# A change to a kernel

A Trainium2 kernel in raw Bass. Each change is traced through the code before it is run; then its result is given, and at the end why.

## The inputs

The reference program's inputs, by name, type and shape:

~~~text
x: float32 [3125, 256]
src: int32 [50000]
dst: int32 [50000]
edge_weight1: float32 [50000, 1]
L0_gnn_mW1: float32 [513, 256]
L0_gnn_mb1: float32 [256]
L0_gnn_ln_g: float32 [256]
L0_gnn_ln_b: float32 [256]
L0_gnn_mW2: float32 [256, 256]
L0_gnn_mb2: float32 [256]
L0_gnn_uW1: float32 [512, 256]
L0_gnn_ub1: float32 [256]
L0_gnn_uW2: float32 [256, 256]
L0_gnn_ub2: float32 [256]
L0_mix_Wqkv: float32 [1536, 256]
L0_mix_Wout: float32 [256, 512]
L0_mix_bout: float32 [256]
L0_ffn_gamma: float32 [256]
L0_ffn_beta: float32 [256]
L0_ffn_Wr: float32 [256, 8]
L0_ffn_br: float32 [8]
L0_ffn_W1: float32 [8, 256, 512]
L0_ffn_b1: float32 [8, 512]
L0_ffn_W2: float32 [8, 512, 256]
L0_ffn_b2: float32 [8, 256]
~~~

## The kernel

This version passes the check below. Parts that the changes do not touch are left out, as marked.

~~~python
import concourse.bass as bass
from concourse import mybir
from contextlib import ExitStack
# ... lines 4 to 9 stand in the diff
ALU = mybir.AluOpType
ACT = mybir.ActivationFunctionType
AX = mybir.AxisListType
# ... lines 13 to 15 left out
class Steps:
    def __init__(self, engine, semaphore):
        self.engine, self.semaphore, self.count, self.turns = engine, semaphore, 0, None
    def did(self, instruction):
        instruction.then_inc(self.semaphore, 1)
        self.count += 1
    def join(self):
        self.engine.wait_ge(self.semaphore, self.count if self.turns is None else self.turns + self.count)
# ... lines 24 to 28 left out
def gps_layer(nc, x, src, dst, edge_weight1, mW1, mb1, ln_g, ln_b, mW2, mb2, uW1, ub1, uW2, ub2,
              Wqkv, Wout, bout, gamma, beta, Wr, br, W1, b1, W2, b2, out):
    N, D = x.shape
    E = src.shape[0]
    NP = 125
    NB = N // NP
    EC = E // NP
    KD = D // 128
    G = 2
    UE = 128 * G
# ... lines 39 to 44 stand in the diff
    PLACES = RUNS * CHUNK
    UNIT_CHUNKS = UE // CHUNK
    UNITS = ((E + NB * GROUPS * (CHUNK - 1)) // CHUNK + NB * (UNIT_CHUNKS - 1)) // UNIT_CHUNKS
    TILES = UNITS * G
    CHUNKS = UNITS * UNIT_CHUNKS
    LOADS = 4
    LT = TILES // LOADS
# ... lines 52 to 55 left out
    NE, _, HID = W1.shape
    HC = HID // 128
    TOPK = 2
# ... lines 59 to 68 stand in the diff
    with ctx:
        def sem(name):
            return ctx.enter_context(nc.semaphore(name))
        base = (nc.sbuf_base + 31) // 32 * 32
        place, size_of, filled, cursor = {}, {}, {}, [base]
        def region(name, size):
            place[name], size_of[name], filled[name] = cursor[0], size, 0
            cursor[0] += (size + 31) // 32 * 32
# ... lines 77 to 83 stand in the diff
        def inside(name, shape, dt, owner):
            t = at(name, shape, dt, owner, filled[owner])
            filled[owner] += nbytes(shape, dt)
            assert filled[owner] <= size_of[owner], (owner, name, filled[owner])
            return t
        NODE = NB * D * 4
# ... lines 90 to 100 left out
        res = at("res_t", [128, NB, D], F32, "res")
        xn = at("xn_t", [128, NB, D], F32, "blocks")
        agg = at("agg_t", [128, NB, D], F32, "blocks")
        xnT = at("xnT_t", [128, NB, KD, 128], F32, "turned")
        src_hi = at("src_hi_t", [128, NB, D], F32R, "src_hi")
        src_lo = at("src_lo_t", [128, NB, D], F32R, "src_lo")
        recs = at("recs_t", [128, TILES, 4], F32, "edges")
        onehot = at("onehot_t", [128, NB, EC], F16, "turned")
        early = [0]
        def first_use(name, shape, dt, owner="blocks"):
            t = at(name, shape, dt, owner, early[0])
            early[0] += nbytes(shape, dt)
            return t
        src_i, dst_i = (first_use(n, [128, EC], I32) for n in ("src_i_t", "dst_i_t"))
        d2_f, src_f, row_f, place_f = (first_use(n, [128, EC], F32) for n in ("d2_f_t", "src_f_t", "row_f_t", "place_f_t"))
# ... lines 116 to 151 stand in the diff
        wout_nat = at("wout_nat_t", [128, KD, NQ], F32, "work", 28672)
        dst_stage = [at(f"dst_stage{i}", [128, D], F32, "work", 1024 * i) for i in range(2)]
        kv_sq = at("kv_sq_t", [128, 2 * NQ], F32, "work", 2048)
# ... lines 155 to 184 left out
        BATCH = 5
# ... lines 186 to 206 left out
        iota = s("iota", [128, 256])
        earlier = s("earlier", [128, 128])
# ... lines 209 to 230 left out
        wmean = at("wmean", [128, KD * 2 * HEADS], F32, "work", 15360)
        lb_bc = at("lb_bc_t", [128, KD, 128], F32, "work", 17408)
        shift = at("shift_t", [128, D], F32, "work", 18432)
# ... lines 234 to 239 stand in the diff
        fence = s("fence", [1, TURN])
        nw_t = s("nw_t", [128, 2, G])
# ... lines 242 to 282 left out
        def bank(b, n=512, rows=128, first=0):
            return ps[0:rows, b, first:first + n]
        edges_in, x_in, mw1_in, bw_in = sem("edges_in"), sem("x_in"), sem("mw1_in"), sem("bw_in")
        wmix_in, small_in, upd_w_in, uw1_in = sem("wmix_in"), sem("small_in"), sem("upd_w_in"), sem("uw1_in")
        zeros_out, recs_in = sem("zeros_out"), sem("recs_in")
        consts, fills, sort_consts = sem("consts"), sem("fills"), sem("sort_consts")
        dve_step, act_step, pool_step = sem("dve_step"), sem("act_step"), sem("pool_step")
# ... lines 290 to 301 stand in the diff
        kv_ps, sq_sb, v_sb, ss_ok, kvsd_ok, kn_ok, dots_ps = (sem(n) for n in (
            "kv_ps", "sq_sb", "v_sb", "ss_ok", "kvsd_ok", "kn_ok", "dots_ps"))
        wrg_ok, router_ps, logit0_ok, hpre_ps, mixed_ps, mixed_ok, hpre_sb = (sem(n) for n in (
            "wrg_ok", "router_ps", "logit0_ok", "hpre_ps", "mixed_ps", "mixed_ok", "hpre_sb"))
        wkv_centered, diag_ok, mixP_ps, mixP_sb, mixG_ps, mixG_sb = (sem(n) for n in (
            "wkv_centered", "diag_ok", "mixP_ps", "mixP_sb", "mixG_ps", "mixG_sb"))
        row_in = [sem(f"row_in{k}") for k in range(TURN)]
        hot_ready, hotT_ps, hotT_sb, pre_ps, pre_sb, msg1_sb, msg1n_sb = (sem(n) for n in (
            "hot_ready", "hotT_ps", "hotT_sb", "pre_ps", "pre_sb", "msg1_sb", "msg1n_sb"))
        hot_weight, rstd_ok, newton_step = sem("hot_weight"), sem("rstd_ok"), sem("newton_step")
        msg1T_ps, msg1T_sb, msg1T_lo_sb, w2_split, msg2_ps, msg2_sb, sum_ps, sum_sb = (sem(n) for n in (
            "msg1T_ps", "msg1T_sb", "msg1T_lo_sb", "w2_split", "msg2_ps", "msg2_sb", "sum_ps", "sum_sb"))
        aggT_ps, aggT_sb, hid_ps, hid_pre, hid_sb, upd_ps, x2_ok = (sem(n) for n in (
            "aggT_ps", "aggT_sb", "hid_ps", "hid_pre", "hid_sb", "upd_ps", "x2_ok"))
        var2_ok, sd2_ok, rstd2_ok, xm_ok, x2T_ps, x2T_sb, logit_ps = (sem(n) for n in (
            "var2_ok", "sd2_ok", "rstd2_ok", "xm_ok", "x2T_ps", "x2T_sb", "logit_ps"))
        gap_ok, exp_ok, hotk_ok, route_ps, tile_ok = (sem(n) for n in (
            "gap_ok", "exp_ok", "hotk_ok", "route_ps", "tile_ok"))
        token_ok, xm_out, total_in, list_ok, list_read, list_ps, rows_ok = (sem(n) for n in (
            "token_ok", "xm_out", "total_in", "list_ok", "list_read", "list_ps", "rows_ok"))
        w1_in, w2_in = sem("w1_in"), sem("w2_in")
        slot_in = [sem(f"slot_in{k}") for k in range(4)]
        added = [sem(f"added{i}") for i in range(2)]
        total_zero, gate_ok, sz_sb = sem("total_zero"), sem("gate_ok"), sem("sz_sb")
        sum_in, sum_ok = [sem(f"sum_in{g}") for g in range(5)], sem("sum_ok")
        sxT_ps, sxT_sb, sh_ps, sh_pre, sh_sb, shT_ps, shT_lead, shT_sb, sy_ps, sy_sb = (sem(n) for n in (
# ... lines 328 to 334 stand in the diff
        LAST = UNITS + 9
        PEEL = (UNITS // TURN - 1) * TURN
# ... lines 337 to 346 left out
        def after(engine, semaphore, count):
            if not isinstance(count, int) or count > 0:
                engine.wait_ge(semaphore, count)
# ... lines 350 to 379 left out
        def _(sp):
            sp.dma_start(src_i[0:NP, :], src.rearrange("(p c) -> p c", p=NP)).then_inc(src_in, 16)
            sp.dma_start(dst_i[0:NP, :], dst.rearrange("(p c) -> p c", p=NP)).then_inc(edges_in, 16)
            sp.dma_start(d2_f[0:NP, :], edge_weight1.rearrange("(p c) a -> p (c a)", p=NP)).then_inc(edges_in, 16)
# ... lines 384 to 390 stand in the diff
            sp.dma_start(bw[0:1, :], mb1.rearrange("(a n) -> a n", a=1)).then_inc(bw_in, 16)
            sp.dma_start(bw[1:2, :], mW1[2 * D:2 * D + 1, :]).then_inc(bw_in, 16)
            sp.dma_start(w2c_raw[:], mW2.rearrange("(k p) n -> p k n", p=128)).then_inc(small_in, 16)
            with nc.allow_non_contiguous_dma("vectors of 256 values, one value a partition"):
                for t, v in ((g_col, ln_g), (b_col, ln_b), (ub1_col, ub1), (gamma_col, gamma), (beta_col, beta)):
                    sp.dma_start(t[:], v.rearrange("(k p) -> p k", p=128)).then_inc(small_in, 16)
                sp.dma_start(mb2_bc[:], mb2.partition_broadcast(128)).then_inc(small_in, 16)
                sp.dma_start(wr_sb[:], Wr.rearrange("(k p) e -> p k e", p=128)).then_inc(small_in, 16)
                sp.dma_start(br_bc[:], br.partition_broadcast(128)).then_inc(small_in, 16)
            sp.dma_start(bias_bc[:], ub2.partition_broadcast(128)).then_inc(upd_w_in, 16)
            sp.dma_start(bout_bc[:], bout.partition_broadcast(128)).then_inc(upd_w_in, 16)
# ... lines 402 to 409 stand in the diff
                  .then_inc(recs_in, 16)
            sp.dma_start(flat(totals[1]).rearrange("p (a b) -> p a b", b=125),
                         zero_chunks[:, 0:125].unsqueeze(1).broadcast_to([128, N * D // 128 // 125, 125]))\
              .then_inc(total_zero, 16)
            for t in range(NB):
                sp.wait_ge(dst_sb, t + 1)
# ... lines 416 to 418 left out
            sp.wait_ge(mixG_sb, KD)
            sp.dma_start(uw1_sb[:], uW1.rearrange("(k p) n -> p k n", p=128)).then_inc(uw1_in, 16)
            sp.wait_ge(pre_ps, UNITS)
            for e in range(NE):
                sp.dma_start(w1_sb[:, e], W1[e].rearrange("(k p) h -> p k h", p=128)).then_inc(w1_in, 16)
            sp.dma_start(b1_bc[:].rearrange("p e h -> p (e h)"),
                         b1.rearrange("e h -> (e h)").partition_broadcast(128)).then_inc(w1_in, 16)
            sp.wait_ge(x2_ok, NB)
            for e in range(NE):
                sp.dma_start(w2_sb[:, e], W2[e].rearrange("(k p) n -> p k n", p=128)).then_inc(w2_in, 16)
            sp.dma_start(b2_bc[:].rearrange("p e n -> p (e n)"),
                         b2.rearrange("e n -> (e n)").partition_broadcast(128)).then_inc(w2_in, 16)
            sp.dma_start(totals[0][0:N].rearrange("(p t) d -> p t d", p=NP), res[0:NP]).then_inc(total_in, 16)
            for i in range(2):
                sp.wait_ge(added[i], 8 * SLOT_TILES)
            for g in range(5):
                F = slice(PART * g, PART * (g + 1))
                sp.dma_start(sum_a[:, F], flat(totals[0])[:, F]).then_inc(sum_in[g], 16)
            for g in range(5):
                F = slice(PART * g, PART * (g + 1))
                sp.wait_ge(sum_ok, g + 1)
                sp.dma_start(flat(out)[:, F], sum_a[:, F]).then_inc(stored, 16)
            sp.wait_ge(stored, 80)
        @block.gpsimd
        def _(pool):
            st = Steps(pool, pool_step)
            st.did(pool.iota(iota[:], [[1, 256]], channel_multiplier=0, allow_small_or_imprecise_dtypes=True))
            st.did(pool.memset(ident[:], 0.0))
# ... lines 447 to 452 stand in the diff
            pool.affine_select(out=earlier[:], in_=ones[:], compare_op=ALU.is_gt, fill=0.0, base=0,
                               pattern=[[1, 128]], channel_multiplier=-1).then_inc(consts, 1)
            st.did(pool.affine_select(out=bw_sel[:], in_=ones[0:2, :], compare_op=ALU.is_ge, fill=0.0, base=0,
                                      pattern=[[1, 128]], channel_multiplier=-NP))
            st.join()
            pool.affine_select(out=bw_sel[:], in_=bw_sel[:], compare_op=ALU.is_ge, fill=0.0, base=NP - 1,
                               pattern=[[-1, 128]], channel_multiplier=NP).then_inc(consts, 1)
            pool.memset(eps2_col[:], EPS * EPS).then_inc(consts, 1)
# ... lines 461 to 479 stand in the diff
                               pattern=[[0, GROUPS]], channel_multiplier=1).then_inc(sort_consts, 1)
            pool.iota(run_of[:], [[1, RUN_ROWS]], channel_multiplier=0,
# ... lines 482 to 490 stand in the diff
            for g in range(GROUPS):
                pool.wait_ge(sort_ok, g + 1)
                pool.wait_ge(chunk_ok, g + 1)
                for j in range(RUNS):
# ... lines 495 to 501 stand in the diff
            HALF = TURN // 2
            LATER = 3
# ... lines 504 to 538 left out
            pool.iota(token[:], [[0, TOPK], [1, NB]], base=1, channel_multiplier=NB,
                      allow_small_or_imprecise_dtypes=True).then_inc(token_ok, 1)
            pool.iota(spare_row[:], [[0, 1]], base=N + 1, channel_multiplier=1,
                      allow_small_or_imprecise_dtypes=True).then_inc(token_ok, 1)
# ... lines 543 to 564 left out
                fetch(n + AHEAD)
        @block.tensor
# ... lines 567 to 573 stand in the diff
                    m = turn(bank(4 - 2 * c + q // 4, 128, first=q % 4 * 128), wkv_nat[:, q, c * 128:c * 128 + 128], 128)
                m.then_inc(wT_ps, 1)
            for j in range(QC):
# ... lines 577 to 602 stand in the diff
                              group_d[0:NB + 1, :], start=True, stop=True).then_inc(prep_ps, 1)
                    pe.wait_ge(prep_ok, UNITS_LE_OK)
                    pe.matmul(bank(6, UNITS, rows=1), ones[0:NB, 0:1], unit_le[0:NB, :], start=True, stop=True)\
                      .then_inc(prep_ps, 1)
# ... lines 607 to 625 stand in the diff
            pe.wait_ge(wrg_ok, 1)
            for k in range(KD):
# ... lines 628 to 698 left out
                                  start=(j == 0), stop=(j == QC - 1))
                m.then_inc(mixG_ps, 1)
# ... lines 701 to 710 stand in the diff
            for c, blocks in enumerate(CH):
                t0, nb = blocks[0], len(blocks)
# ... lines 713 to 897 left out
        def stage_dst(act, t):
            act.wait_ge(tab_ps, t + 1)
            if t >= 2:
                act.wait_ge(dst_out[t % 2], 16 * (t // 2))
            act.activation(dst_stage[t % 2][0:NP, :], bank(4 + t % 2, D, rows=NP), ACT.Copy).then_inc(dst_sb, 1)
# ... lines 903 to 908 stand in the diff
            A(wkvT[:, 1, :], ps[:, 2:4, :].rearrange("p a n -> p (a n)"), ACT.Copy).then_inc(wT_sb, 1)
            act.wait_ge(wT_ps, 3)
            A(woutT[:].rearrange("p j n -> p (j n)"), ps[:, 0:2, :].rearrange("p a n -> p (a n)"), ACT.Copy)\
                .then_inc(wT_sb, 1)
            act.wait_ge(sort_consts, N_SORT)
            act.wait_ge(prep_ok, BOUNDS_OK)
# ... lines 915 to 931 stand in the diff
            for t in range(NB):
                act.wait_ge(xnT_ps, t + 1)
                A(xnT[:, t, :, 0:NP], bank(t % 2, KD * NP).rearrange("p (k n) -> p k n", k=KD), ACT.Copy)\
# ... lines 935 to 938 left out
            for t in range(NB):
# ... lines 940 to 943 left out
                A(kv_sq[0:NP, :], ps[0:NP, b:b + 2, :].rearrange("p a n -> p (a n)"), ACT.Square).then_inc(sq_sb, 1)
                if t >= 2:
                    act.wait_ge(dots_ps, t - 1)
                A(v_n[t % 2][0:NP, :], ps[0:NP, b + 1, :], ACT.Copy).then_inc(v_sb, 1)
                act.wait_ge(ss_ok, t + 1)
                A(kv_ss[0:NP, :], kv_ss[0:NP, :], ACT.Sqrt, bias=eps_col[0:NP, :], scale=1.0 / HD).then_inc(kvsd_ok, 1)
# ... lines 950 to 952 left out
            for c in range(KD):
                act.wait_ge(mixG_ps, c + 1)
                A(mixG[:, c, :], bank(2 + c, D), ACT.Copy, scale=1.0 / N).then_inc(mixG_sb, 1)
# ... lines 956 to 963 stand in the diff
                for f in range(KD):
                    m = A(xnT[:, blocks[0]:blocks[0] + len(blocks), f, 0:NP],
# ... lines 966 to 968 left out
            def edge_step(n, k):
                m_ = n - 6
                if here(m_, UNITS):
# ... lines 972 to 974 left out
                    A(msg1T_f[:, k % 2], bank(3 + k % 2, 128, first=SPLIT), ACT.Copy).then_inc(msg1T_sb, 1)
                m_ = n - 5
                kk = (k - 5) % TURN
                if here(m_, UNITS):
                    act.wait_ge(rstd_ok, m_ // 2 + 1 if isinstance(m_, int) else pairs + (k - 5) // 2 + 1)
                    after(act, msg1T_ps, m_ - 1)
                    for j in range(G):
                        m = A(msg1n[:, (k + 1) % 2, j, :], msg1[:, kk, j, :], ACT.Identity,
                              bias=nw_b[:, kk, j:j + 1], scale=nw_y[:, kk, j:j + 1])
# ... lines 984 to 999 left out
            pairs = 0
            for n in range(-1, TURN):
                edge_step(n, n % TURN)
            with act.Fori(1, UNITS // TURN - 1) as i:
                pairs = TURN // 2 * i
# ... lines 1005 to 1041 left out
            def slots_step(n, k):
                m_ = n - 3
                if here(m_, SLOT_TILES):
# ... lines 1045 to 1048 left out
                    A(slot_z[(k + 1) % 2][:], slot_y[(k + 1) % 2][:], ACT.Copy,
                      scale=gate_now[:, (k + 3) % 4:(k + 3) % 4 + 1]).then_inc(sz_sb, 1)
                m_ = n + 1
                if here(m_, SLOT_TILES):
                    act.wait_ge(sxT_ps, m_ + 1)
                    after(act, sh_ps, m_ - 1)
                    for c in range(KD):
                        m = A(slot_xT[(k + 1) % 2][:, c, :], bank(0, 128, first=c * 128), ACT.Identity,
                              bias=beta_col[:, c:c + 1], scale=gamma_col[:, c:c + 1])
# ... lines 1058 to 1081 left out
        def _(dve):
            st = Steps(dve, dve_step)
            def step(ins):
                st.did(ins)
# ... lines 1086 to 1091 stand in the diff
            step(dve.tensor_scalar(row_f[R], row_f[R], ROUND, None, ALU.add))
            step(dve.tensor_scalar(row_f[R], row_f[R], -ROUND, None, ALU.add))
# ... lines 1094 to 1104 stand in the diff
            step(dve.tensor_tensor_scan(cum_f[B], count_f[B], count_f[B], 0.0, ALU.add, ALU.bypass))
            by_group = lambda t: t[B].rearrange("p (g c) -> p g c", c=GC)
            step(dve.tensor_tensor(count_f[B], cum_f[B], count_f[B], ALU.subtract))
# ... lines 1108 to 1111 left out
            dve.tensor_copy(nw_t[B, 0, 0:1], group_k[B, 0:1]).then_inc(prep_ok, 1)
# ... lines 1113 to 1116 left out
            dve.tensor_copy(nw_t[B, 0, 0:1], unit_n[B]).then_inc(prep_ok, 1)
            step(dve.tensor_tensor_scan(first_k[B], group_k[B], group_k[B], 0.0, ALU.add, ALU.bypass))
            step(dve.tensor_tensor(first_k[B], first_k[B], group_k[B], ALU.subtract))
            step(dve.tensor_tensor(group_c[B], group_c[B], first_k[B], ALU.add))
# ... lines 1121 to 1128 stand in the diff
            dve.wait_ge(prep_ps, FIRST_PS)
            units = bank(6, 1, rows=NB + 1, first=EC)
            dve.scalar_tensor_tensor(group_d[C], units.broadcast_to([NB + 1, GROUPS]), float(UNIT_CHUNKS), group_c[C],
# ... lines 1132 to 1171 stand in the diff
            land(GROUPS - 1)
            dve.wait_ge(small_in, 16 * SMALL)
# ... lines 1174 to 1182 left out
            dve.memset(nw_t[:], 0.0).then_inc(wrg_ok, 1)
# ... lines 1184 to 1226 left out
            for t in range(NB):
# ... lines 1228 to 1239 left out
                dve.tensor_tensor(k_n[t % 2][R].rearrange("p (h d) -> p h d", d=HD),
                                  ps[R, b, :].rearrange("p (h d) -> p h d", d=HD),
                                  kv_rs[R].unsqueeze(2).broadcast_to([NP, HEADS, HD]), ALU.mult).then_inc(kn_ok, 1)
# ... lines 1243 to 1246 left out
            st.did(dve.tensor_copy(pair(k_n[0][0:HD, :])[:, :, 0:HD], pair(bank(6, rows=HD))[:, :, 0:HD]))
            st.did(dve.tensor_copy(pair(k_n[0][HD:128, :])[:, :, HD:128], pair(ps[HD:128, 6, :])[:, :, HD:128]))
# ... lines 1249 to 1254 stand in the diff
            blk = {}
            nw = Steps(dve, newton_step)
# ... lines 1257 to 1283 left out
            def edge_step(n, k, turn_rows):
# ... lines 1285 to 1290 left out
                if here(m_, UNITS):
                    after(dve, sum_ps, m_ - TURN + 1)
                    rows = recs[:, bass.ds(G * m_, G), 1:2]
# ... lines 1294 to 1443 left out
            for g in range(KT // BATCH):
                if g >= 2:
                    dve.wait_ge(list_read, g - 1)
                C = slice(BATCH * g, BATCH * g + BATCH)
                wide = lambda v, n: v[R, C].unsqueeze(2).broadcast_to([NP, BATCH, n])
# ... lines 1449 to 1527 left out
~~~

## The check

Each version is built for the chip and then run in the instruction-level simulator with its race detector on. The run must end, and the outputs must be finite and agree with the reference within bounds. A version can fail by a data race, a semaphore race, a deadlock, NaN or inf, wrong values, a read of memory that it has not written, or a refusal by the build. The simulator fills memory that was never written with NaN and refuses most reads of bytes that still belong to an earlier tile. The race detector takes semaphore waits and drains, with what follows from them, as order. Queue order serves between TensorE's matmuls and transposes, except in the row-tile case below; on another engine it does not order a compute instruction's write after an earlier compute instruction's read, whatever the distance. It also counts as data races, when nothing orders them, two engines on one PSUM bank and 32-partition quadrant, reads included; two matmuls from different row tiles of one tiling mode into one bank and quadrant; and two Pool instructions in which different Q7 cores both read or both write the same 16 partitions, the cores being counted from each operand's start partition. A wait on an engine's compute instruction covers its earlier compute instructions. Most reads of SBUF or PSUM bytes last written under another tensor's name are refused, padding included.

## Change 1, to the kernel above

~~~diff
--- before.py
+++ after.py
@@ -4,6 +4,7 @@
 F32 = mybir.dt.float32
 F32R = mybir.dt.float32r
 F16 = mybir.dt.float16
+BF16 = mybir.dt.bfloat16
 I32 = mybir.dt.int32
 U32 = mybir.dt.uint32
 U16 = mybir.dt.uint16
@@ -39,6 +40,9 @@
     TURN = 10
     CHUNK = 4
     GC = 25
+    GP = (GC + 1) // 2
+    FIELDS = 3
+    PIECES = 6
     GROUPS = EC // GC
     RUNS = -(-(NP * GC + NB * (CHUNK - 1)) // (CHUNK * 128))
     RUN_ROWS = 128 * RUNS
@@ -59,10 +63,10 @@
     SLOT_TILES = (TOPK * N + NE * 127) // 128
     KT = TOPK * NB
     HR = NP + 2
-    assert EC % GC == 0 and TILES % LOADS == 0 and LT <= 128 and CHUNK * RUN_ROWS <= 4096
+    assert EC % GC == 0 and TILES % LOADS == 0 and LT <= 128 and CHUNK * RUN_ROWS <= 4096 and NP + 2 <= 128
     assert NP * NB == N and NP * EC == E and SLOT_TILES % 2 == 0 and D == 256
     dst_table = nc.dram_tensor("dst_table", [N, D], F32).ap()
-    sorted_edges = nc.dram_tensor("sorted_edges", [2 * CHUNKS + GROUPS * RUN_ROWS, 4 * CHUNK], F32).ap()
+    sorted_edges = nc.dram_tensor("sorted_edges", [2 * CHUNKS + GROUPS * RUN_ROWS, FIELDS * CHUNK], F32).ap()
     xm_table = nc.dram_tensor("xm_table", [N, D], F32).ap()
     totals = [nc.dram_tensor(f"total{i}", [N + 128, D], F32).ap() for i in range(2)]
     ctx = ExitStack()
@@ -77,7 +81,7 @@
         def at(name, shape, dt, owner, byte=0):
             return nc.alloc_sbuf_tensor_at(name, shape, dt, offset=place[owner] + byte)
         def nbytes(shape, dt):
-            n = {F16: 2, U16: 2}.get(dt, 4)
+            n = {F16: 2, BF16: 2, U16: 2}.get(dt, 4)
             for k in shape[1:]:
                 n *= k
             return (n + 31) // 32 * 32
@@ -116,36 +120,47 @@
         place_i, place_j = (first_use(n, [128, EC], I32) for n in ("place_i_t", "place_j_t"))
         blk_h = first_use("blk_h_t", [128, EC], F16)
         run_of = first_use("run_of_t", [32, RUN_ROWS], F32)
-        reached = first_use("reached_t", [32, 2, RUN_ROWS], F32)
-        zero_chunks = first_use("zero_chunks_t", [128, CHUNKS * 4 * CHUNK // 128 // 8], F32)
+        reached_f = first_use("reached_f_t", [32, RUN_ROWS], F32)
+        reached = first_use("reached_t", [32, 2, RUN_ROWS], BF16)
+        zero_chunks = first_use("zero_chunks_t", [128, CHUNKS * FIELDS * CHUNK // 128 // 8], F32)
         assert early[0] <= NODE
         early[0] = 20000
         count_f, cum_f = (first_use(n, [32, EC], F32, "turned") for n in ("count_f_t", "cum_f_t"))
-        from_f = first_use("from_f_t", [32, EC], F32R, "turned")
+        from_f = first_use("from_f_t", [32, EC], F32, "turned")
+        from_i, from_j = (at(n, [32, EC], I32, "work", 8256 + 1600 * i) for i, n in enumerate(("from_i_t", "from_j_t")))
+        from_h = at("from_h_t", [32, 2, EC], F16, "work", 11456)
         group_n, group_k, group_o, group_d, group_c, first_k = (
             first_use(n, [32, GROUPS], F32, "turned")
             for n in ("group_n_t", "group_k_t", "group_o_t", "group_d_t", "group_c_t", "first_k_t"))
-        group_i = first_use("group_i_t", [32, GROUPS], I32, "turned")
+        group_i, group_j = (first_use(n, [32, GROUPS], I32, "turned") for n in ("group_i_t", "group_j_t"))
+        group_h = first_use("group_h_t", [32, GROUPS, 2], BF16, "turned")
         unit_n = first_use("unit_n_t", [32, 1], F32, "turned")
         unit_i = first_use("unit_i_t", [32, 1], I32, "turned")
         unit_e = first_use("unit_e_t", [32, 1], F32, "turned")
         half_col = first_use("half_col_t", [32, 1], F32, "turned")
         assert early[0] <= NODE
-        earlier_h = at("earlier_h_t", [128, 128], F16, "src_lo")
-        pick_h = at("pick_h_t", [128, 2 * NB - 1], F16, "src_lo", 256)
-        spread_f = at("spread_f_t", [32, NB * NP], F32, "src_hi")
-        spread = at("spread_t", [32, NB * NP], F32R, "src_lo", 384)
-        unit_le = at("unit_le_t", [32, UNITS], F32, "src_lo", 12928)
-        backward = at("backward_t", [32, 32], F32, "src_lo", 13952)
-        assert 2 * NODE >= 2 * GC * 4 * (128 + 4 * PLACES) + GC * 4 * PLACES
-        lane_hot_e = at("lane_hot_e_t", [128, 2, GC, 128], F32R, "src_hi")
-        place_val = at("place_val_t", [128, 2, GC, 4, PLACES], F32R, "src_hi", 2 * GC * 512)
-        place_hot = at("place_hot_t", [128, GC, PLACES], F32, "src_hi", 2 * GC * 512 + 2 * GC * 16 * PLACES)
-        lane_e, place_e, dst_e, row_e = (at(n, [128, EC], F32, "work", 1600 * i)
-                                         for i, n in enumerate(("lane_e_t", "place_e_t", "dst_e_t", "row_e_t")))
-        w_hi_e, w_lo_e = (at(n, [128, EC], F32R, "work", 1600 * (4 + i)) for i, n in enumerate(("w_hi_e_t", "w_lo_e_t")))
-        sort_sb = at("sort_sb_t", [128, GROUPS, RUNS, CHUNK, 4], F32, "edges")
-        table_in = at("table_in_t", [128, LOADS, 512], F32, "work", 20480)
+        earlier_h = at("earlier_h_t", [128, 128], F16, "src_lo", 16384)
+        pick_h = at("pick_h_t", [128, 2 * NB - 1], F16, "src_lo", 16640)
+        unit_le = at("unit_le_t", [32, UNITS], F32, "src_lo", 14336)
+        backward = at("backward_t", [32, 32], F32, "src_lo", 15360)
+        sorting = [0]
+        def sort_use(name, shape, dt):
+            t = at(name, shape, dt, "src_hi", sorting[0])
+            sorting[0] += nbytes(shape, dt)
+            assert sorting[0] <= NODE + 14336
+            return t
+        lane_hot_e = sort_use("lane_hot_e_t", [128, 2, GP, 128, 2], BF16)
+        place_val = sort_use("place_val_t", [128, 2, GP, PIECES, PLACES, 2], BF16)
+        place_hot = sort_use("place_hot_t", [128, GP, PLACES, 2], BF16)
+        part_w = sort_use("part_w_t", [128, PLACES], F32)
+        pieces = sort_use("pieces_t", [128, 2, PIECES, PLACES], F32)
+        pairs_f = at("pairs_f_t", [128, 128, 2], F32, "work", 14336)
+        pair_iota = at("pair_iota_t", [128, 128, 2], BF16, "work", 15360)
+        rest_f = at("rest_f_t", [128, EC], F32, "work", 6656)
+        edge_h = at("edge_h_t", [128, PIECES + 2, GROUPS, 2 * GP], BF16, "work")
+        lane_h, place_h, dst_hi_h, dst_lo_h, row_h, w1_h, w2_h, w3_h = (edge_h[:, i] for i in range(PIECES + 2))
+        sort_sb = at("sort_sb_t", [128, GROUPS, RUNS, CHUNK, FIELDS], F32, "edges")
+        table_in = at("table_in_t", [128, LOADS, FIELDS * 128], F32, "work", 20480)
         bias_bc = at("bias_bc_t", [128, D], F32, "work", 32768)
         bout_bc = at("bout_bc_t", [128, D], F32, "work", 33792)
         wkv_nat = at("wkv_nat_t", [128, 2 * QC, D], F32, "work", 20480)
@@ -234,6 +249,7 @@
         beta_bc = at("beta_bc_t", [128, KD, 128], F32, "work", 14336)
         chunk_to = s("chunk_to", [128, GROUPS, RUNS], I32)
         run_row = s("run_row", [128, RUNS])
+        run_to = s("run_to", [128, RUNS])
         token = s("token", [128, TOPK * NB])
         spare_row = s("spare_row", [128, 1])
         stage_idx = s("stage_idx", [128, 2, TURN], I32)
@@ -290,12 +306,13 @@
         wT_ps, wT_sb = sem("wT_ps"), sem("wT_sb")
         src_in, onehot_ok, place_ps, placed, prep_ps, prep_ok = (sem(n) for n in (
             "src_in", "onehot_ok", "place_ps", "placed", "prep_ps", "prep_ok"))
+        from_in = sem("from_in")
         COUNTS_PS, STARTS_PS, FIRST_PS, RUNS_D_PS, UNITS_PS = range(1, 6)
         CHUNKS_OK, UNITS_N_OK, FROM_OK, RUNS_D_OK, UNITS_LE_OK, BOUNDS_OK, UNITS_OK = range(1, 8)
         reached_ok, sort_in, sort_ps, sort_ok, chunk_ps, chunk_ok = (sem(n) for n in (
             "reached_ok", "sort_in", "sort_ps", "sort_ok", "chunk_ps", "chunk_ok"))
         scattered, table_ps = sem("scattered"), sem("table_ps")
-        table_sb = sem("table_sb")
+        table_sb, w_lo_ok = sem("table_sb"), sem("w_lo_ok")
         var_ok, sd_ok, xn_ok, xnT_ps, xnT_sb = sem("var_ok"), sem("sd_ok"), sem("xn_ok"), sem("xnT_ps"), sem("xnT_sb")
         pads_ok, tab_ps, tab_sb, dst_sb = sem("pads_ok"), sem("tab_ps"), sem("tab_sb"), sem("dst_sb")
         dst_out = [sem(f"dst_out{i}") for i in range(2)]
@@ -328,7 +345,8 @@
             "sxT_ps", "sxT_sb", "sh_ps", "sh_pre", "sh_sb", "shT_ps", "shT_lead", "shT_sb", "sy_ps", "sy_sb"))
         w2_lead_ok, w2_rest_ok = sem("w2_lead_ok"), sem("w2_rest_ok")
         stored = sem("stored")
-        N_CONST, N_FILL, N_SORT = 4, 1, 6
+        N_CONST, N_FILL, N_SORT = 4, 1, 5
+        SORT_IN = 2 + PIECES
         N_DST = [(NB + 1) // 2, NB // 2]
         SMALL = 9
         CH = [list(range(t, min(t + 4, NB))) for t in range(0, NB, 4)]
@@ -384,7 +402,6 @@
             sp.dma_start(wkv_nat[:], Wqkv[NQ:3 * NQ, :].rearrange("(q p) c -> p q c", p=128)).then_inc(wmix_in, 16)
             sp.dma_start(wout_nat[:], Wout.rearrange("(o p) f -> p o f", p=128)).then_inc(wmix_in, 16)
             sp.dma_start(wq_nat[:], Wqkv[0:NQ, :].rearrange("(q p) c -> p q c", p=128)).then_inc(wmix_in, 16)
-            sp.dma_start(res[0:NP], x.rearrange("(p t) d -> p t d", p=NP)).then_inc(x_in, 16)
             for k in range(KD):
                 sp.dma_start(mw1_sb[:, k], mW1[0:2 * D, :].rearrange("(a k p) n -> k p a n", a=2, p=128)[k])\
                   .then_inc(mw1_in, 16)
@@ -402,8 +419,10 @@
             sp.dma_start(uw2_sb[:], uW2.rearrange("(k p) n -> p k n", p=128)).then_inc(upd_w_in, 16)
             sp.wait_ge(fills, N_FILL)
             sp.dma_start(sorted_edges[0:CHUNKS].rearrange("(p a b) f -> p a (b f)", p=128, a=8),
-                         zero_chunks[:].unsqueeze(1).broadcast_to([128, 8, CHUNKS * 4 * CHUNK // 128 // 8]))\
+                         zero_chunks[:].unsqueeze(1).broadcast_to([128, 8, CHUNKS * FIELDS * CHUNK // 128 // 8]))\
               .then_inc(zeros_out, 16)
+            sp.wait_ge(from_in, 32)
+            sp.dma_start(res[0:NP], x.rearrange("(p t) d -> p t d", p=NP)).then_inc(x_in, 16)
             def load_table():
                 sp.wait_ge(scattered, 16 * GROUPS * RUNS)
                 sp.dma_start(table_in[0:LT], sorted_edges[0:CHUNKS].rearrange("(g p q) f -> p g (q f)", g=LOADS, p=LT))\
@@ -447,6 +466,7 @@
             st.did(pool.memset(ones[:], 1.0))
             st.did(pool.memset(eps_col[:], EPS))
             pool.memset(zero_chunks[:], 0.0).then_inc(fills, 1)
+            st.did(pool.memset(edge_h[:, :, :, GC:2 * GP], 0.0))
             st.join()
             pool.affine_select(out=ident[:], in_=ident[:], compare_op=ALU.not_equal, fill=1.0, base=0,
                                pattern=[[-1, 128]], channel_multiplier=1).then_inc(consts, 1)
@@ -461,19 +481,18 @@
             one_h = pool.memset(earlier_h[:], 1.0)
             st.did(one_h)
             st.did(pool.memset(pick_h[:], 0.0))
-            st.did(pool.memset(spread_f[:], 1.0))
+            st.did(pool.iota(pairs_f[:], [[1, 128], [0, 2]], channel_multiplier=0,
+                             allow_small_or_imprecise_dtypes=True))
             st.did(pool.memset(half_col[:], 0.5))
             st.did(pool.iota(group_c[:], [[RUN_ROWS, GROUPS]], base=CHUNKS, channel_multiplier=0,
                              allow_small_or_imprecise_dtypes=True))
             st.did(pool.memset(group_k[:], 0.0))
             st.did(pool.memset(unit_n[:], 0.0))
             st.join()
-            pool.affine_select(out=earlier_h[:], in_=earlier_h[:], compare_op=ALU.is_gt, fill=0.0, base=0,
-                               pattern=[[1, 128]], channel_multiplier=-1).then_inc(sort_consts, 1)
+            st.did(pool.affine_select(out=earlier_h[:], in_=earlier_h[:], compare_op=ALU.is_gt, fill=0.0, base=0,
+                                      pattern=[[1, 128]], channel_multiplier=-1))
             pool.affine_select(out=pick_h[:], in_=pick_h[:], compare_op=ALU.not_equal, fill=1.0, base=1 - NB,
                                pattern=[[1, 2 * NB - 1]], channel_multiplier=0).then_inc(sort_consts, 1)
-            st.did(pool.affine_select(out=spread_f[:], in_=spread_f[:], compare_op=ALU.is_ge, fill=0.0, base=0,
-                                      pattern=[[1, NB * NP]], channel_multiplier=-NP))
             st.did(pool.affine_select(out=backward[:], in_=ident[0:32, 0:32], compare_op=ALU.not_equal, fill=-1.0, base=-1,
                                       pattern=[[1, 32]], channel_multiplier=-1))
             pool.affine_select(out=group_c[:], in_=group_c[:], compare_op=ALU.is_ge, fill=0.0, base=-NB,
@@ -482,9 +501,13 @@
                       allow_small_or_imprecise_dtypes=True).then_inc(sort_consts, 1)
             pool.iota(run_row[:], [[128, RUNS]], channel_multiplier=1,
                       allow_small_or_imprecise_dtypes=True).then_inc(sort_consts, 1)
-            st.join()
-            pool.affine_select(out=spread[:], in_=spread_f[:], compare_op=ALU.is_ge, fill=0.0, base=NP - 1,
-                               pattern=[[-1, NB * NP]], channel_multiplier=NP).then_inc(sort_consts, 1)
+            st.did(pool.tensor_copy(pair_iota[:], pairs_f[:]))
+            st.join()
+            st.did(pool.affine_select(out=earlier_h[:], in_=earlier_h[:], compare_op=ALU.is_ge, fill=64.0, base=NP - 1,
+                                      pattern=[[0, 128]], channel_multiplier=-1))
+            st.join()
+            pool.affine_select(out=earlier_h[:], in_=earlier_h[:], compare_op=ALU.is_ge, fill=1.0, base=NP,
+                               pattern=[[0, 128]], channel_multiplier=-1).then_inc(sort_consts, 1)
             def carry_wait(k):
                 st.did(pool.tensor_tensor(fence[:, k:k + 1], eps_col[0:1, :], eps_col[0:1, :], ALU.add))
             pool.wait_ge(zeros_out, 16)
@@ -495,7 +518,7 @@
                     pool.indirect_dma_start(
                         out=sorted_edges, out_offset=bass.IndirectOffsetOnAxis(chunk_to[:, g, j:j + 1], 0),
                         in_=sort_sb[:, g, j].rearrange("p c f -> p (c f)"), in_offset=None).then_inc(scattered, 16)
-            pool.wait_ge(table_sb, LOADS)
+            pool.wait_ge(w_lo_ok, LOADS)
             pool.wait_ge(mixG_sb, KD)
             for i in range(2):
                 pool.wait_ge(dst_out[i], 16 * N_DST[i])
@@ -567,7 +590,19 @@
         def _(pe):
             def turn(out_, in_, rows):
                 return pe.transpose(out_, in_, ident[0:rows, 0:rows])
+            pe.wait_ge(sort_consts, N_SORT)
+            for b in range(NB):
+                pe.wait_ge(onehot_ok, b + 1)
+                m = pe.matmul(bank(6, EC, rows=NB), pick_h[0:NP, NB - 1 - b:2 * NB - 1 - b], onehot[0:NP, b, :],
+                              start=(b == 0), stop=(b == NB - 1))
+            m.then_inc(prep_ps, 1)
             pe.wait_ge(consts, N_CONST)
+            pe.wait_ge(prep_ok, CHUNKS_OK)
+            pe.matmul(bank(7, GROUPS, rows=NB + 1, first=320), earlier[0:NB, 0:NB + 1], group_k[0:NB, :],
+                      start=True, stop=True).then_inc(prep_ps, 1)
+            pe.wait_ge(prep_ok, UNITS_N_OK)
+            pe.matmul(bank(6, 1, rows=NB + 1, first=EC), earlier[0:NB, 0:NB + 1], unit_n[0:NB, :],
+                      start=True, stop=True).then_inc(prep_ps, 1)
             pe.wait_ge(wmix_in, 48)
             for c in range(KD):
                 for q in range(2 * QC):
@@ -577,26 +612,13 @@
                 for o in range(KD):
                     m = turn(bank(j // 2, 128, first=j % 2 * D + o * 128), wout_nat[:, o, j * 128:j * 128 + 128], 128)
             m.then_inc(wT_ps, 1)
-            pe.wait_ge(sort_consts, N_SORT)
-            for b in range(NB):
-                pe.wait_ge(onehot_ok, b + 1)
-                m = pe.matmul(bank(6, EC, rows=NB), pick_h[0:NP, NB - 1 - b:2 * NB - 1 - b], onehot[0:NP, b, :],
-                              start=(b == 0), stop=(b == NB - 1))
-            m.then_inc(prep_ps, 1)
-            pe.wait_ge(prep_ok, CHUNKS_OK)
-            pe.matmul(bank(7, GROUPS, rows=NB + 1, first=320), earlier[0:NB, 0:NB + 1], group_k[0:NB, :],
-                      start=True, stop=True).then_inc(prep_ps, 1)
-            pe.wait_ge(prep_ok, UNITS_N_OK)
-            pe.matmul(bank(6, 1, rows=NB + 1, first=EC), earlier[0:NB, 0:NB + 1], unit_n[0:NB, :],
-                      start=True, stop=True).then_inc(prep_ps, 1)
-            pe.wait_ge(prep_ok, FROM_OK)
+            pe.wait_ge(from_in, 32)
             pe.wait_ge(wT_sb, KD + 1)
             for b in range(NB):
                 if b >= 4:
                     pe.wait_ge(placed, b - 3)
-                pe.matmul(bank(b % 4, EC, rows=NP), earlier_h[0:NP, 0:NP], onehot[0:NP, b, :], start=True, stop=False)
-                pe.matmul(bank(b % 4, EC, rows=NP), spread[0:NB, b * NP:b * NP + NP], from_f[0:NB, :],
-                          start=False, stop=True).then_inc(place_ps, 1)
+                pe.matmul(bank(b % 4, EC, rows=NP), earlier_h[0:HR, 0:NP], onehot[0:HR, b, :], start=True, stop=True)\
+                  .then_inc(place_ps, 1)
                 if b == 3:
                     pe.wait_ge(prep_ok, RUNS_D_OK)
                     pe.matmul(bank(7, GROUPS, rows=NB + 1, first=352), backward[0:NB + 1, 0:NB + 1],
@@ -607,19 +629,19 @@
             pe.wait_ge(placed, NB)
             pe.wait_ge(prep_ok, BOUNDS_OK)
             for g in range(GROUPS):
-                pe.wait_ge(sort_in, 5 * (g + 1))
+                pe.wait_ge(sort_in, SORT_IN * (g + 1))
                 if g >= 2:
                     pe.wait_ge(sort_ok, g - 1)
                     pe.wait_ge(chunk_ok, g - 1)
                 for c in range(GC):
-                    m = pe.matmul(bank(g % 2, 4 * PLACES), lane_hot_e[0:NP, g % 2, c, :],
-                                  place_val[0:NP, g % 2, c].rearrange("p v t -> p (v t)"),
+                    m = pe.matmul(bank(g % 2, PIECES * PLACES), lane_hot_e[0:NP, g % 2, c // 2, :, c % 2],
+                                  place_val[0:NP, g % 2, c // 2].rearrange("p v t b -> p (v t) b")[:, :, c % 2],
                                   start=(c == 0), stop=(c == GC - 1))
                 m.then_inc(sort_ps, 1)
                 pe.wait_ge(reached_ok, g + 1)
                 for j in range(RUNS):
-                    m = pe.matmul(bank(4 + g % 2, 1, first=j), reached[0:NB + 1, g % 2, j * 128:j * 128 + 128],
-                                  group_n[0:NB + 1, g:g + 1], start=True, stop=True)
+                    m = pe.matmul(bank(4 + g % 2, 2, first=2 * j), reached[0:NB + 1, g % 2, j * 128:j * 128 + 128],
+                                  group_h[0:NB + 1, g, :], start=True, stop=True)
                 m.then_inc(chunk_ps, 1)
             pe.wait_ge(sort_ok, GROUPS)
             pe.wait_ge(chunk_ok, GROUPS)
@@ -701,10 +723,10 @@
             pe.wait_ge(recs_in, 16)
             for g in range(LOADS):
                 if g >= 2:
-                    pe.wait_ge(table_sb, g - 1)
-                for v in range(4):
-                    m = turn(bank(6 + g % 2, LT, first=v * LT), table_in[0:LT, g].rearrange("p (e f) -> p f e", f=4)[:, v, :],
-                             LT)
+                    pe.wait_ge(w_lo_ok, g - 1)
+                for v in range(FIELDS):
+                    m = turn(bank(6 + g % 2, LT, first=v * LT),
+                             table_in[0:LT, g].rearrange("p (e f) -> p f e", f=FIELDS)[:, v, :], LT)
                 m.then_inc(table_ps, 1)
             pe.wait_ge(mixG_sb, KD)
             pe.wait_ge(uw1_in, 16)
@@ -903,6 +925,9 @@
         @block.scalar
         def _(act):
             A = act.activation
+            act.wait_ge(prep_ok, FROM_OK)
+            for i in range(2):
+                act.dma_start(onehot[NP + i:NP + i + 1], from_h[0:NB, i, :]).then_inc(from_in, 16)
             act.wait_ge(wT_ps, 1)
             A(wkvT[:, 0, :], ps[:, 4:6, :].rearrange("p a n -> p (a n)"), ACT.Copy).then_inc(wT_sb, 1)
             act.wait_ge(wT_ps, 2)
@@ -915,17 +940,20 @@
             def reach(g):
                 if g >= 2:
                     act.wait_ge(chunk_ps, g - 1)
-                A(reached[0:NB + 1, g % 2], run_of[0:NB + 1], ACT.Sign, bias=group_o[0:NB + 1, g:g + 1]).then_inc(act_step, 1)
+                after(act, reached_ok, g)
+                A(reached_f[0:NB + 1], run_of[0:NB + 1], ACT.Sign, bias=group_o[0:NB + 1, g:g + 1]).then_inc(act_step, 1)
                 act.wait_ge(act_step, g + 1)
-                A(reached[0:NB + 1, g % 2], reached[0:NB + 1, g % 2], ACT.Identity, bias=half_col[0:NB + 1, :], scale=0.5)\
+                A(reached[0:NB + 1, g % 2], reached_f[0:NB + 1], ACT.Identity, bias=half_col[0:NB + 1, :], scale=0.5)\
                     .then_inc(reached_ok, 1)
             reach(0)
             for g in range(GROUPS):
                 if g + 1 < GROUPS:
                     reach(g + 1)
                 act.wait_ge(sort_ps, g + 1)
-                A(sort_sb[:, g].rearrange("p j c f -> p f j c"),
-                  bank(g % 2, 4 * PLACES).rearrange("p (f j c) -> p f j c", f=4, c=CHUNK), ACT.Copy).then_inc(sort_ok, 1)
+                after(act, chunk_ok, g - 1)
+                A(pieces[:, g % 2].rearrange("p v t -> p (v t)"), bank(g % 2, PIECES * PLACES), ACT.Copy)
+                A(sort_sb[:, g, :, :, 1], bank(g % 2, PLACES, first=2 * PLACES).rearrange("p (j c) -> p j c", c=CHUNK),
+                  ACT.Copy).then_inc(sort_ok, 1)
             act.wait_ge(consts, N_CONST)
             act.wait_ge(var_ok, 1)
             A(rstd[0:NP], meanvar[0:NP, :, 1], ACT.Sqrt, bias=eps_col[0:NP, :]).then_inc(sd_ok, 1)
@@ -956,8 +984,10 @@
             act.wait_ge(scattered, 16 * GROUPS * RUNS)
             for g in range(LOADS):
                 act.wait_ge(table_ps, g + 1)
-                A(recs[:, g * LT:g * LT + LT, :].rearrange("p t f -> p f t"),
-                  bank(6 + g % 2, 4 * LT).rearrange("p (f t) -> p f t", f=4), ACT.Copy).then_inc(table_sb, 1)
+                A(recs[:, g * LT:g * LT + LT, 0:2].rearrange("p t f -> p f t"),
+                  bank(6 + g % 2, 2 * LT).rearrange("p (f t) -> p f t", f=2), ACT.Copy)
+                w_hi = recs[:, g * LT:g * LT + LT, 2].bitcast(F32R)
+                A(w_hi, bank(6 + g % 2, LT, first=2 * LT), ACT.Copy).then_inc(table_sb, 1)
             act.wait_ge(small_in, 16 * SMALL)
             for c, blocks in enumerate(CH):
                 act.wait_ge(hpre_ps, c + 1)
@@ -1086,6 +1116,8 @@
                 st.join()
             R = slice(0, NP)
             B, C = slice(0, NB), slice(0, NB + 1)
+            by_col = lambda t: t[R].rearrange("p (g c) -> p g c", c=GC)
+            edge = lambda t: t[R, :, 0:GC]
             dve.wait_ge(src_in, 16)
             step(dve.tensor_copy(src_f[R], src_i[R]))
             step(dve.tensor_scalar(row_f[R], src_f[R], 1.0 / NB, 0.5 / NB - 0.5, ALU.mult, ALU.add))
@@ -1094,11 +1126,6 @@
             step(dve.scalar_tensor_tensor(blk_h[R], row_f[R], -float(NB), src_f[R], ALU.mult, ALU.add))
             for b in range(NB):
                 dve.tensor_scalar(onehot[R, b, :], blk_h[R], float(b), None, ALU.is_equal).then_inc(onehot_ok, 1)
-            dve.wait_ge(edges_in, 32)
-            st.did(dve.tensor_copy(dst_e[R], dst_i[R]))
-            st.did(dve.tensor_scalar(row_e[R], row_f[R], 1.0, None, ALU.add))
-            step(dve.tensor_copy(w_hi_e[R], d2_f[R]))
-            st.did(dve.tensor_tensor(w_lo_e[R], d2_f[R], w_hi_e[R].bitcast(F32), ALU.subtract))
             dve.wait_ge(prep_ps, COUNTS_PS)
             dve.wait_ge(sort_consts, N_SORT)
             step(dve.tensor_copy(count_f[B], bank(6, EC, rows=NB)))
@@ -1121,8 +1148,14 @@
             dve.wait_ge(prep_ps, STARTS_PS)
             starts = bank(7, GROUPS, rows=NB + 1, first=320)
             step(dve.scalar_tensor_tensor(group_d[B], starts[B], float(CHUNK), by_group(count_f)[:, :, 0], ALU.mult, ALU.subtract))
-            dve.tensor_tensor(by_group(from_f), by_group(count_f), group_d[B].unsqueeze(2).broadcast_to([NB, GROUPS, GC]),
-                              ALU.add).then_inc(prep_ok, 1)
+            step(dve.tensor_tensor(by_group(from_f), by_group(count_f),
+                                   group_d[B].unsqueeze(2).broadcast_to([NB, GROUPS, GC]), ALU.add))
+            step(dve.tensor_copy(from_i[B], from_f[B]))
+            step(dve.tensor_scalar(from_j[B], from_i[B], 6, None, ALU.logical_shift_right))
+            st.did(dve.tensor_copy(from_h[B, 0], from_j[B]))
+            step(dve.tensor_scalar(from_i[B], from_i[B], 63, None, ALU.bitwise_and))
+            step(dve.tensor_copy(from_h[B, 1], from_i[B]))
+            dve.tensor_copy(nw_t[B, 0, 0:1], from_f[B, 0:1]).then_inc(prep_ok, 1)
             dve.wait_ge(prep_ok, FROM_OK)
             st.did(dve.tensor_scalar(group_o[C], starts, -1.0, 0.5, ALU.mult, ALU.add))
             step(dve.tensor_tensor(group_c[C], group_c[C], starts, ALU.subtract))
@@ -1132,40 +1165,66 @@
                                      ALU.mult, ALU.add).then_inc(prep_ok, 1)
             step(dve.tensor_tensor(unit_e[B], units[B], unit_n[B], ALU.add))
             dve.tensor_scalar(unit_le[B], iota[B, 0:UNITS], unit_e[B], None, ALU.is_ge).then_inc(prep_ok, 1)
+            dve.wait_ge(edges_in, 32)
+            dve.wait_ge(sort_consts, N_SORT)
+            st.did(dve.tensor_scalar(place_i[R], dst_i[R], 63, None, ALU.bitwise_and))
+            st.did(dve.tensor_scalar(place_j[R], dst_i[R], 6, 6, ALU.logical_shift_right, ALU.logical_shift_left))
+            st.did(dve.tensor_copy(edge(w1_h), by_col(d2_f)))
+            st.join()
+            st.did(dve.tensor_copy(edge(dst_lo_h), by_col(place_i)))
+            st.did(dve.tensor_copy(edge(dst_hi_h), by_col(place_j)))
+            st.did(dve.tensor_tensor(by_col(rest_f), by_col(d2_f), edge(w1_h), ALU.subtract))
+            st.did(dve.tensor_scalar(edge(row_h), by_col(row_f), 1.0, None, ALU.add))
+            st.join()
+            step(dve.tensor_copy(edge(w2_h), by_col(rest_f)))
+            step(dve.tensor_tensor(by_col(rest_f), by_col(rest_f), edge(w2_h), ALU.subtract))
+            st.did(dve.tensor_copy(edge(w3_h), by_col(rest_f)))
             for b in range(NB):
                 dve.wait_ge(place_ps, b + 1)
                 after(dve, placed, b)
                 dve.copy_predicated(place_f[R], onehot[R, b, :].bitcast(U16), bank(b % 4, EC, rows=NP)).then_inc(placed, 1)
                 if b == 4:
                     dve.wait_ge(prep_ps, RUNS_D_PS)
-                    step(dve.tensor_copy(group_n[C], bank(7, GROUPS, rows=NB + 1, first=352)))
-                    dve.tensor_copy(nw_t[C, 0, 0:1], group_n[C, 0:1]).then_inc(prep_ok, 1)
+                    step(dve.tensor_copy(group_i[C], bank(7, GROUPS, rows=NB + 1, first=352)))
+                    step(dve.tensor_scalar(group_j[C], group_i[C], 255, None, ALU.bitwise_and))
+                    step(dve.tensor_tensor(group_i[C], group_i[C], group_j[C], ALU.subtract))
+                    st.did(dve.tensor_copy(group_h[C, :, 0], group_i[C]))
+                    step(dve.tensor_copy(group_h[C, :, 1], group_j[C]))
+                    dve.tensor_copy(nw_t[C, 0, 0:1], group_i[C, 0:1]).then_inc(prep_ok, 1)
                     dve.wait_ge(prep_ps, UNITS_PS)
                     step(dve.tensor_scalar(unit_blk[:], bank(6, UNITS, rows=1), float(NB - 1), None, ALU.min))
                     dve.memset(nw_t[:], 1.0).then_inc(prep_ok, 1)
             dve.wait_ge(placed, NB)
             step(dve.tensor_copy(place_i[R], place_f[R]))
             step(dve.tensor_scalar(place_j[R], place_i[R], 2, 127, ALU.logical_shift_right, ALU.bitwise_and))
-            step(dve.tensor_copy(lane_e[R], place_j[R]))
+            step(dve.tensor_copy(edge(lane_h), by_col(place_j)))
             step(dve.tensor_scalar(place_j[R], place_i[R], 9, 2, ALU.logical_shift_right, ALU.logical_shift_left))
             step(dve.tensor_scalar(place_i[R], place_i[R], CHUNK - 1, None, ALU.bitwise_and))
-            step(dve.tensor_tensor(place_e[R], place_i[R], place_j[R], ALU.add))
+            step(dve.tensor_tensor(edge(place_h), by_col(place_i), by_col(place_j), ALU.add))
             def land(g):
+                dve.wait_ge(sort_ok, g + 1)
+                piece = lambda v: pieces[:, g % 2, v].rearrange("p (j c) -> p j c", c=CHUNK)
+                st.did(dve.tensor_tensor(sort_sb[:, g, :, :, 0], piece(0), piece(1), ALU.add))
+                step(dve.tensor_tensor(part_w[:].rearrange("p (j c) -> p j c", c=CHUNK), piece(3), piece(4), ALU.add))
+                st.did(dve.tensor_tensor(sort_sb[:, g, :, :, 2], part_w[:].rearrange("p (j c) -> p j c", c=CHUNK),
+                                         piece(5), ALU.add))
                 dve.wait_ge(chunk_ps, g + 1)
-                dve.tensor_tensor(chunk_to[:, g], bank(4 + g % 2, RUNS), run_row[:], ALU.add).then_inc(chunk_ok, 1)
+                ends = bank(4 + g % 2, 2 * RUNS).rearrange("p (j h) -> p j h", h=2)
+                st.did(dve.tensor_tensor(run_to[:], ends[:, :, 0], run_row[:], ALU.add))
+                st.join()
+                dve.tensor_tensor(chunk_to[:, g], ends[:, :, 1], run_to[:], ALU.add).then_inc(chunk_ok, 1)
+            st.join()
             for g in range(GROUPS):
                 if g >= 2:
                     dve.wait_ge(sort_ps, g - 1)
-                Q = slice(GC * g, GC * g + GC)
-                wide = lambda v, n: v[R, Q].unsqueeze(2).broadcast_to([NP, GC, n])
-                dve.tensor_tensor(lane_hot_e[R, g % 2], iota[R, 0:128].unsqueeze(1).broadcast_to([NP, GC, 128]),
-                                  wide(lane_e, 128), ALU.is_equal).then_inc(sort_in, 1)
-                after(dve, sort_in, 5 * g)
-                step(dve.tensor_tensor(place_hot[R], iota[R, 0:PLACES].unsqueeze(1).broadcast_to([NP, GC, PLACES]),
-                                       wide(place_e, PLACES), ALU.is_equal))
-                for v, value in enumerate((dst_e, row_e, w_hi_e, w_lo_e)):
-                    value = value if v < 2 else value[:].bitcast(F32)
-                    dve.tensor_tensor(place_val[R, g % 2, :, v], place_hot[R], wide(value, PLACES), ALU.mult)\
+                pairs = lambda v, n: v[R, g].rearrange("p (a b) -> p a b", b=2).unsqueeze(2).broadcast_to([NP, GP, n, 2])
+                iota_of = lambda n: pair_iota[R, 0:n].unsqueeze(1).broadcast_to([NP, GP, n, 2])
+                dve.tensor_tensor(lane_hot_e[R, g % 2], iota_of(128), pairs(lane_h, 128), ALU.is_equal).then_inc(sort_in, 1)
+                after(dve, sort_in, SORT_IN * g)
+                dve.tensor_tensor(place_hot[R], iota_of(PLACES), pairs(place_h, PLACES), ALU.is_equal).then_inc(sort_in, 1)
+                dve.wait_ge(sort_in, SORT_IN * g + 2)
+                for v, value in enumerate((dst_hi_h, dst_lo_h, row_h, w1_h, w2_h, w3_h)):
+                    dve.tensor_tensor(place_val[R, g % 2, :, v], place_hot[R], pairs(value, PLACES), ALU.mult)\
                        .then_inc(sort_in, 1)
                 if g:
                     land(g - 1)
@@ -1249,6 +1308,11 @@
             st.join()
             dve.memset(agg[:], 0.0).then_inc(diag_ok, 1)
             dve.wait_ge(diag_ok, 1)
+            for g in range(LOADS):
+                dve.wait_ge(table_sb, g + 1)
+                T = slice(g * LT, g * LT + LT)
+                dve.tensor_tensor(recs[:, T, 3].bitcast(F32R), bank(6 + g % 2, LT, first=2 * LT), recs[:, T, 2], ALU.subtract)\
+                   .then_inc(w_lo_ok, 1)
             for t in range(NB):
                 dve.wait_ge(mixed_ps, t + 1)
                 dve.tensor_tensor(res[R, t, :], res[R, t, :], bank(t % 2, D, rows=NP), ALU.add).then_inc(mixed_ok, 1)
~~~

### Trace

1. The diff, hunk by hunk.
- BF16, `GP` = 13, `FIELDS` = 3, `PIECES` = 6; `sorted_edges` rows shrink to 12 floats; `nbytes` learns BF16.
- Allocation: `reached_f`, `reached` (bf16), `from_i/j/h`, `group_j`, `group_h`, `sort_use` tensors in "src_hi", `pairs_f`, `pair_iota`, `rest_f`, `edge_h` in "work"; `spread` goes; `run_to`.
- Semaphores `from_in`, `w_lo_ok`; `N_SORT` 5; `SORT_IN` 8.
- SP: the `x` load moves behind `from_in` 32.
- Pool: pad memset of `edge_h`, `pairs_f` iota, rows 125 and 126 of `earlier_h` filled, wait on `w_lo_ok`.
- PE: count matmuls move first; one place matmul over `HR` rows; bf16 sort matmuls; `chunk_ps` matmul two columns wide; three table transposes.
- ACT: two DMAs into `onehot`; `reach` through `reached_f`; two copies out of bank `g % 2`; split table copy.
- DVE: `from_h`, edge pieces, `group_h`, new `land`, eight `sort_in` increments, `w_lo_ok` loop.

2. Sizes. RUNS = ceil((3125 + 3·NB)/512) = 7 for NB up to 153, so PLACES = 28 and RUN_ROWS = 896. The 1600-byte spacing of `[.., EC]` 4-byte tensors points to EC = 400, GROUPS = 16. PIECES·PLACES = 168 columns fit one bank.

3. Do the new tensors overlap? `edge_h` is 8·16·26·2 = 6656 bytes from 0; `rest_f` 6656–8256; `from_i` 8256, `from_j` 9856; `from_h` 11456–13056; `pairs_f` 14336–15360; `pair_iota` 15360–15872. They are disjoint. `sort_use`: 13312 + 17472 + 1472 + 128 + 1344 = 33728 bytes. The old assert needed 2·NODE ≥ 48000 + 2800, so NODE ≥ 25400 and NODE + 14336 ≥ 39736. The assert holds. `unit_le` ending by `backward` gives 1024 bytes, as before. `beta_bc` and `wmean` share bytes with `pairs_f` and `pair_iota`; their writers are in lines left out.

4. `sort_consts`: removed are the increments on `earlier_h` and `spread`; added is one on the last `earlier_h` select. The count is `pick_h`, `group_c`, `run_of`, `run_row`, `earlier_h` = 5 = `N_SORT`. The fifth is the last Pool instruction, so a wait for 5 covers `pair_iota`, `backward` and the pad memset. Each rewrite of `earlier_h` has an `st.join()` before it.

5. Place matmul. Select one keeps p ≤ 124 and fills 64 above; select two keeps p ≤ 125 and fills 1 above. Row 125 is 64, row 126 is 1. ACT's DMA i writes `from_h[0:NB, i, :]` into partition 125 + i of `onehot`, so the sum is rank + 64·(from >> 6) + (from & 63). Both parts are exact in F16. The DMA waits `prep_ok` FROM_OK, given after stepped writes of `from_h`; PE waits `from_in` 32. The DMA touches other partitions than DVE's `onehot[R]`. This closes.

6. Can the reordering deadlock? PE's STARTS and FIRST matmuls need CHUNKS_OK and UNITS_N_OK, which DVE gives after COUNTS_PS. FROM_OK needs STARTS_PS. ACT then issues the DMAs and serves `wT_ps`. SP issues `zeros_out` before waiting `from_in`, and nothing before FROM_OK needs `x_in`. No cycle appears. The count matmuls use banks 6 and 7, the weight transposes banks 0 to 5.

7. `prep_ok` still increments once per stage: the `from_f` increment is replaced by the `nw_t` copy. The order of the `nw_t` writes rests on the `step` joins between them, on `dve.wait_ge(prep_ok, FROM_OK)` and on waits in lines left out.

8. `sort_in` on DVE. g = 0: increments 1 and 2, wait 2, six products, total 8. g = 1: `after(dve, sort_in, 8)` orders the `place_hot` rewrite after the reads. g = 15: wait 120, then 122, end 128 = 8·16, PE's last wait. `lane_hot_e[g % 2]` is rewritten after `sort_ps` g − 1. The strided operands read only c ≤ 24, and the pad column was zeroed and covered by step 4.

9. `pieces[:, g % 2]`. ACT writes after `chunk_ok` g − 1, the last instruction of `land(g − 2)`, which covers DVE's reads. DVE reads after `sort_ok` g + 1, carried by the second copy, which covers the first. PE rewrites bank `g % 2` after `sort_ok` g − 1. DVE does not read that bank. Pool's scatter waits both `sort_ok` and `chunk_ok`.

10. `land`: is the rewrite of `run_to` ordered after the previous group's read? In `land(0)` the last instruction reads `run_to` and increments only `chunk_ok`. In `land(1)` the write of `run_to` comes later. Between them DVE waits `sort_in` 16 and 18; the increments 17 and 18 come from instructions issued after `land(0)`, so wait 18 covers the read. For the last pair, `land(14)` is followed directly by `land(15)`; there `step(... part_w ...)` joins on later DVE instructions before `run_to` is written. `part_w` was read under `st.did` and joined in the same `land`. Both close.

11. `reach(g)`: `after(act, reached_ok, g)` orders the `reached_f` rewrite after the earlier read; `act_step` orders the read. `reached` holds 0 or 1, exact in bf16. `group_h` splits into a multiple of 256 and a byte; both are exact in bf16 at these magnitudes, negatives included. Bank `4 + g % 2` takes columns 2j, 2j + 1 up to 13, each matmul `start=True` with nothing accumulating.

12. Table phase, bank `6 + g % 2`. PE: wait `w_lo_ok` g − 1, write, increment `table_ps`. ACT: wait `table_ps` g + 1, two reads, increment `table_sb`. DVE: wait `table_sb` g + 1, read, increment `w_lo_ok`. For g = 0, DVE reads bank 6 while ACT may read bank 7 for g = 1. For g = 2, PE writes bank 6 after `w_lo_ok` 1, ACT follows PE. For g = 3, bank 7 after `w_lo_ok` 2. The Trainium skill, page "PSUM — Partial Sum Buffer", counts two engines on one bank and quadrant as a collision, reads included; this chain serialises them. DVE's instruction has one PSUM input.

13. After the table phase: DVE's last read of bank 7 (`w_lo_ok` 4) is new and later than ACT's. The next PE writes (`CH` loop) follow `mixG_sb` and `uw1_in` only in the printed lines. Whether they use bank 6 or 7, and what guards them, is in lines left out. A guard on `table_sb` would not cover DVE's reads.

14. Progress there: DVE waits `table_sb` after `diag_ok`; ACT reaches its table loop after `mixG_sb`, PE after `mixG_ps`. `recs_in` follows `scattered`, which needs only the sort. PE's g = 2 needs `w_lo_ok` 1, which needs `table_sb` 1. No printed wait forms a cycle. `mixed_ps` comes afterwards.

15. F32R. ACT writes `recs[..., 2].bitcast(F32R)`, DVE reads it as F32 and writes field 3 as F32R; w_hi + w_lo rebuilds the weight. All four fields of `recs` are written under its name. `sort_sb` shrinks inside "edges"; ACT waits `scattered` before writing `recs`, and DVE follows through `table_sb`. Whether the builder accepts a stride-4 F32R output from ACT, the Trainium skill does not say.

16. Values. `dst_hi` is a multiple of 64 and `dst_lo` ≤ 63. `row + 1` ≤ 125. Three bf16 pieces carry 24 bits of the weight. One-hot products sum exactly in fp32. Piece 2 is `row_h`, copied to field 1 from `first=2 * PLACES`; fields 0 and 2 match the old meaning. `dst_hi` is exact while dst >> 6 < 256.

17. Removed blocks. The early `edges_in` wait reappears before `dst_i` and `d2_f` are read. PE's FROM_OK wait is implied by `from_in`. `place_i` and `place_j` are read under `st.did`, joined, then rewritten after `placed` NB. `edge(w3_h)` is joined before the group loop. `tensor_copy(nw_t, group_i)` converts an int32 to fp32.

18. Weighing. No fault follows from the printed lines. The riskiest new access is DVE's read of bank `6 + g % 2`, closed within the loop by `pe.wait_ge(w_lo_ok, g - 1)` and `dve.wait_ge(table_sb, g + 1)`. The open points are the reuse of banks 6 and 7 after that loop (a possible race) and builder checks on the F32R and bf16 operands. The forecast is a pass.

Verdict before the run: it passes the check (chance of passing: 62 in 100).

### Result

The version passed the check. It also gave the right result on a Trainium2 chip.

## Why change 1 passed

A near version read memory that it had not written, or went out of bounds:

~~~text
RuntimeError: Attempt to read data for sbuf tensor recs_t_55 (id: 13) accessed memory that's potentially conflicting with
  - recs_r_t_56 (line 82, 
~~~

From that version to this one:

~~~diff
--- before.py
+++ after.py
@@ -110,5 +110,4 @@
         src_lo = at("src_lo_t", [128, NB, D], F32R, "src_lo")
         recs = at("recs_t", [128, TILES, 4], F32, "edges")
-        recs_r = at("recs_r_t", [128, TILES, 4], F32R, "edges")
         onehot = at("onehot_t", [128, NB, EC], F16, "turned")
         early = [0]
@@ -988,5 +987,5 @@
                 A(recs[:, g * LT:g * LT + LT, 0:2].rearrange("p t f -> p f t"),
                   bank(6 + g % 2, 2 * LT).rearrange("p (f t) -> p f t", f=2), ACT.Copy)
-                w_hi = recs_r[:, g * LT:g * LT + LT, 2]
+                w_hi = recs[:, g * LT:g * LT + LT, 2].bitcast(F32R)
                 A(w_hi, bank(6 + g % 2, LT, first=2 * LT), ACT.Copy).then_inc(table_sb, 1)
             act.wait_ge(small_in, 16 * SMALL)
@@ -1313,5 +1312,5 @@
                 dve.wait_ge(table_sb, g + 1)
                 T = slice(g * LT, g * LT + LT)
-                dve.tensor_tensor(recs_r[:, T, 3], bank(6 + g % 2, LT, first=2 * LT), recs[:, T, 2], ALU.subtract)\
+                dve.tensor_tensor(recs[:, T, 3].bitcast(F32R), bank(6 + g % 2, LT, first=2 * LT), recs[:, T, 2], ALU.subtract)\
                    .then_inc(w_lo_ok, 1)
             for t in range(NB):
~~~

The version holds because all four fields of `recs` are written under the name `recs_t`. ACT writes fields `0:2` directly and field 2 through `recs[:, g * LT:g * LT + LT, 2].bitcast(F32R)`. DVE reads `recs[:, T, 2]` after `dve.wait_ge(table_sb, g + 1)` and writes `recs[:, T, 3].bitcast(F32R)`. A bitcast changes the dtype of the access, not the tensor.

The near version laid a second tensor, `recs_r_t`, over the same bytes of "edges" and wrote fields 2 and 3 through it. The message names that pair: a read of `recs_t_55` conflicting with `recs_r_t_56`. The refused read is likely DVE's `recs[:, T, 2]` in the `w_lo_ok` loop at g = 0, the first printed read under `recs` after ACT's write to `recs_r`; the message does not name the instruction.

The rule comes from the check and the message: most reads of bytes last written under another tensor's name are refused. The bytes and the waits are the same in both versions, so the near version likely computes the same values on a chip (not run). Before the change, one ACT copy wrote all four fields under `recs`, which kept the rule.

The other new hazard, three engines on bank `6 + g % 2`, is closed by the chain `table_ps`, `table_sb`, `w_lo_ok`.

The trace in hindsight. Steps 14 and 16 each have a wrong clause, and neither changes the verdict. Step 16 says that fields 0 and 2 match the old meaning, but field 2 of `sort_sb` held the high part `w_hi_e` and now holds the whole weight, which the table phase splits into fields 2 and 3 of `recs`. Step 14 says that `scattered` needs only the sort, but the scatters also follow `pool.wait_ge(zeros_out, 16)`. Step 15 decided it: "All four fields of `recs` are written under its name" is the line the near version broke. Step 18 named the bank chain as the riskiest access instead; that chain also holds. The result settles step 15's doubt, since the build accepted the strided F32R outputs, and step 13's, since no race was reported on banks 6 and 7 after the table loop. Step 2 inferred EC = 400 from offsets; the old assert in step 3 then bounds NODE only from below, which suffices. Steps 3, 7 and 13 rested on left-out lines. Step 16's bound on `dst >> 6` rested on N, which is 3125 by the printed inputs.

To carry over. When a change writes some fields of an SBUF tensor in another dtype, check that each field is written under the same tensor name it is later read by: a `bitcast` view keeps the name, a second allocation at the same offset does not.
